# A change to a kernel

A Trainium2 kernel in Tile for eight cores. Each change is traced through the code before it is run; then its result is given, and at the end why.

## The inputs

From the reference program:

~~~python
kernel_name = 'mk_macaron_d1_jaxref_r4_ecf8da'
~~~

The reference program's inputs, by name, type and shape, before any split over the cores:

~~~text
L0_attn_x: bfloat16 [2, 1024, 512]
L0_attn_w_q: bfloat16 [512, 512]
L0_attn_w_k: bfloat16 [512, 512]
L0_attn_w_v: bfloat16 [512, 512]
L0_attn_w_o: bfloat16 [512, 512]
L0_ffn_weight: bfloat16 [512, 512]
L0_ffn_bias: bfloat16 [512]
L0_ffn_ln_gamma: bfloat16 [512]
L0_ffn_ln_beta: bfloat16 [512]
~~~

## The kernel

This version passes the check below.

~~~python
import numpy as np
import ml_dtypes
import concourse.bass as bass
import concourse.tile as tile
from concourse import mybir
from concourse.libnrt import ArmIdentity
from concourse.kernels.custom_comms.operand import get_peer_info
BF = mybir.dt.bfloat16
F32 = mybir.dt.float32
I16 = mybir.dt.int16
I32 = mybir.dt.int32
AF = mybir.ActivationFunctionType
AL = mybir.AluOpType
AX = mybir.AxisListType
ET = mybir.EngineType
SHIFT = 35.0
L_LO = 1e-25
L_HI = 1e33
LN_EPS = 1e-5
EPS_LL = 1e-10 / (1.0 + 1e-5)
HALF_LL = 0.5 * (1.0 + 1e-5) ** -0.5
SLOT = (0, 2, 1, 3)
SCALE = float(1.0 / np.sqrt(32.0))
def input_shard_spec():
    heads = (("core_b", "hbm"), None)
    return {
        "L0_attn_x": ("core_a", None, None),
        "L0_attn_w_q": heads,
        "L0_attn_w_k": heads,
        "L0_attn_w_v": heads,
    }
def _constants():
    ident = np.eye(128, dtype=np.float32)
    rot = np.zeros((128, 128), np.float32)
    for p in range(128):
        if p % 32 < 16:
            rot[p + 16, p] = -1.0
        else:
            rot[p - 16, p] = 1.0
    t = np.arange(1024, dtype=np.float32)
    inv = (1.0 / 10000.0 ** (np.arange(0, 32, 2, dtype=np.float32) / np.float32(32))).astype(np.float32)
    fr = np.outer(t, inv)
    emb = np.concatenate([fr, fr], -1)
    cos = np.tile(np.cos(emb).T, (4, 1))
    sin = np.tile(np.sin(emb).T, (4, 1))
    bf = ml_dtypes.bfloat16
    return (
        np.concatenate([ident, rot], 1).astype(bf),
        np.concatenate([cos, sin], 1).astype(np.float32),
    )
_BY = {}
for _k in range(128):
    _a = ArmIdentity(_k, n=128)
    _BY[_a.logical] = _a
def _peer(arm, r):
    dst = _BY[arm.logical - arm.logical % 8 + r].pa
    return get_peer_info(arm.pa, dst)
def kernel(tc, ins, outs):
    nc = tc.nc
    ident_np, trig_np = _constants()
    cst_d = nc.inline_tensor(ident_np, name="cst_tab")
    trig_d = nc.inline_tensor(trig_np, name="trig_tab")
    x_d = ins["L0_attn_x"][0]
    out_d = outs[0]
    with (
        tc.sbuf_pool(name="cpool", bufs=1) as cp,
        tc.sbuf_pool(name="wpool", bufs=1) as wp,
        tc.sbuf_pool(name="stat", bufs=4) as sp,
        tc.sbuf_pool(name="work", bufs=3) as wk,
        tc.sbuf_pool(name="probs", bufs=4) as pb,
        tc.psum_pool(name="psum", bufs=2) as pp,
    ):
        gat = [cp.tile([128, 4, 4, 128], BF, name="gat0"), cp.tile([128, 2, 4, 4, 64], BF, name="gat1")]
        PW = [128, 64, 64]
        crecv = [cp.tile([128, 4, PW[p]], BF, name=f"crecv{p}") for p in range(3)]
        yrecv = [cp.tile([PW[p], 8, 512], BF, name=f"yrecv{p}") for p in range(3)]
        frecv = cp.tile([1, 8, 16], F32, name="frecv")
        crecv_x = cp.tile([128, 4, 256], BF, name="crecv_x")
        yrecv_x = cp.tile([128, 8, 2, 512], BF, name="yrecv_x")
        pid = nc.sync.partition_id()
        with tc.collective(
            replica_groups=[list(range(8))],
            shared_outs=[b[:] for b in (*gat, *crecv, *yrecv, frecv, crecv_x, yrecv_x)],
            sems=17,
        ) as cc:
            g_sem, c_sem, y_sem = cc.sems[0:2], cc.sems[2:5], (cc.sems[5:7], cc.sems[7:9], cc.sems[9:11])
            f_sem, cx_sem, yx_sem, g2_sem, g3_sem = cc.sems[11], cc.sems[12], cc.sems[13:15], cc.sems[15], cc.sems[16]
            def group_send(jobs, with_flag=False):
                total, ftotal = {}, set()
                for arm in tc.SwitchCoreId([ET.Pool], n=128):
                    me = arm.logical % 8
                    g, j = me // 4 * 4, me % 4
                    order = (j ^ 2, j ^ 3, j ^ 1, j) if SLOT[j] < 2 else (j ^ 1, j, j ^ 2, j ^ 3)
                    for k, (dst_of, src_of, recvs) in enumerate(jobs):
                        for r in order:
                            info = _peer(arm, g + r)
                            sem = next(sem for sem, senders, _ in recvs if j in senders)
                            cc.remote_dma(
                                dst_of(j), src_of(r), remote_sem=sem,
                                pid=info.peer_pid, routing_id=info.peer_routing_id,
                                dma_engine_mask=info.peer_dma_mask,
                            )
                        for q, (_, senders, _) in enumerate(recvs):
                            inc = sum(
                                bin(_peer(_BY[arm.logical - me + g + x], me).peer_dma_mask).count("1") for x in senders
                            )
                            total.setdefault((k, q), set()).add(inc)
                    if with_flag:
                        finc = 0
                        for r in range(8):
                            info = _peer(arm, r)
                            cc.remote_dma(
                                frecv[:, me, :], flag[:], remote_sem=f_sem, pid=info.peer_pid,
                                routing_id=info.peer_routing_id, dma_engine_mask=info.peer_dma_mask,
                            )
                            finc += bin(_peer(_BY[arm.logical - me + r], me).peer_dma_mask).count("1")
                        ftotal.add(finc)
                for k, (_, _, recvs) in enumerate(jobs):
                    for q, (sem, _, bufs) in enumerate(recvs):
                        assert len(total[k, q]) == 1, total
                        cc.wait_inc(sem, total[k, q].pop(), acquire=bufs, expected_ns=2200)
                if with_flag:
                    assert len(ftotal) == 1, ftotal
                    cc.wait_inc(f_sem, ftotal.pop(), acquire=[frecv[:]], expected_ns=2200)
            region = tc.manual_schedule(engines={ET.PE, ET.Activation, ET.DVE})
            region.__enter__()
            wf = wp.tile([128, 4, 512], BF, name="wf")
            wv_ = ins["L0_ffn_weight"].rearrange("(o p) f -> p o f", p=128)
            cst = cp.tile([128, 256], BF, name="cst")
            nc.scalar.dma_start(out=wf[:, 0:2, :], in_=wv_[:, 0:2, :])
            nc.scalar.dma_start(out=wf[:, 2:4, :], in_=wv_[:, 2:4, :])
            nc.scalar.dma_start(out=cst[:], in_=cst_d[:, :])
            nc.scalar.preload_act_table_set("natural_log_exp_and_others")
            xs = cp.tile([128, 2, 512], BF, name="xs")
            j = pid % 4
            nc.sync.dma_start(out=xs[:, 0, :], in_=x_d[bass.ds((j % 2) * 256 + (j // 2) * 128, 128), :])
            nc.sync.dma_start(out=xs[0:64, 1, :], in_=x_d[bass.ds(j * 64 + 512, 64), :])
            nc.sync.dma_start(out=xs[64:128, 1, :], in_=x_d[bass.ds(j * 64 + 768, 64), :])
            gb = cp.tile([8, 128], BF, name="gb")
            nc.sync.dma_start(out=gb[0:4, :], in_=ins["L0_ffn_ln_gamma"].rearrange("(a p) -> a p", p=128))
            nc.sync.dma_start(out=gb[4:8, :], in_=ins["L0_ffn_ln_beta"].rearrange("(a p) -> a p", p=128))
            brow0 = cp.tile([1, 512], BF, name="brow0")
            nc.sync.dma_start(out=brow0[:], in_=ins["L0_ffn_bias"].rearrange("(a p) -> a p", a=1))
            wqkv = wp.tile([128, 3, 512], BF, name="wqkv")
            for i, n in enumerate(("L0_attn_w_k", "L0_attn_w_q", "L0_attn_w_v")):
                nc.sync.dma_start(out=wqkv[:, i, :], in_=ins[n][:, :])
            trig = cp.tile([128, 2, 1024], F32, name="trig")
            tv = trig_d[:, :].rearrange("p (a t) -> p a t", a=2)
            wo = wp.tile([128, 4, 512], BF, name="wo")
            nc.sync.dma_start(out=trig[:, :, 0:512], in_=tv[:, :, 0:512])
            nc.sync.dma_start(out=wo[:], in_=ins["L0_attn_w_o"].rearrange("(o p) f -> p o f", p=128))
            nc.sync.dma_start(out=trig[:, :, 512:1024], in_=tv[:, :, 512:1024])
            ident = cst[:, 0:128]
            rot = cst[:, 128:256]
            ones_f = cp.tile([128, 128], F32, name="ones_f")
            nc.vector.memset(ones_f[:], 1.0)
            ones_b = cp.tile([128, 128], BF, name="ones_b")
            nc.vector.memset(ones_b[:], 1.0)
            warm = cp.tile([128, 512], BF, name="warm_rhs")
            nc.vector.memset(warm[:], 0.0)
            eps_ll = cp.tile([128, 1], F32, name="eps_ll")
            nc.vector.memset(eps_ll[:], EPS_LL)
            eps_ln = cp.tile([128, 1], F32, name="eps_ln")
            nc.vector.memset(eps_ln[:], LN_EPS)
            nshift = cp.tile([128, 1], F32, name="nshift")
            nc.vector.memset(nshift[:], -SHIFT)
            mrow = cp.tile([128, 2, 128], BF, name="mrow")
            nc.gpsimd.memset(mrow[:], 0.0)
            nc.gpsimd.memset(mrow[:, 0, 64:128], 1.0)
            nc.gpsimd.memset(mrow[:, 1, 0:64], -1.0e30)
            vaug = cp.tile([128, 8, 4, 33], BF, name="vaug")
            nc.gpsimd.memset(vaug[:, :, :, 32:33], 1.0)
            def moments(src):
                n = src.shape[0]
                st = sp.tile([n, 6], F32, name="st", tag=f"st{n}")
                mv = sp.tile([n, 2], F32, name="mv", tag=f"mv{n}")
                nc.vector.bn_stats(st[:], src)
                nc.vector.bn_aggr(mv[:], st[:])
                return mv
            def rstd(mv, eps):
                n = mv.shape[0]
                rs = sp.tile([n, 1], F32, name="rs", tag=f"rs{n}")
                lnv = sp.tile([n, 1], F32, name="lnv", tag=f"lnv{n}")
                nc.scalar.activation(lnv[:], mv[:, 1:2], AF.Ln, bias=eps[0:n])
                nc.scalar.activation(rs[:], lnv[:], AF.Exp, scale=-0.5)
                return rs
            def ln_stats(src, eps):
                mv = moments(src)
                return mv, rstd(mv, eps)
            def dummy(n, where=None):
                if where is None:
                    where = pp.tile([128, 512], F32, name="warm", tag="big")[:]
                for _ in range(n):
                    nc.tensor.matmul(where, ones_b[:], warm[:], start=True, stop=True)
            def normed(src, mv, rs, tag):
                n = src.shape[0]
                xn = wk.tile([n, 512], BF, name="xn", tag=f"{tag}{n}", bufs=2)
                nc.vector.tensor_scalar(
                    out=xn[:], in0=src, scalar1=mv[:, 0:1], scalar2=rs[:], op0=AL.subtract, op1=AL.mult
                )
                return xn
            def transposed(xn, tag="m"):
                n = xn.shape[0]
                ps = pp.tile([128, 4, n], BF, name="t_ps", tag=tag)
                for ft in range(4):
                    nc.tensor.transpose(ps[:, ft, :], xn[:, ft * 128 : ft * 128 + 128], ident[0:n, 0:n])
                return ps
            def parts(xn, split, tag="m"):
                n = xn.shape[0]
                out = []
                for a, b in ((0, split), (split, 4)):
                    ps = pp.tile([128, b - a, n], BF, name="t_ps", tag=tag)
                    for ft in range(a, b):
                        nc.tensor.transpose(ps[:, ft - a, :], xn[:, ft * 128 : ft * 128 + 128], ident[0:n, 0:n])
                    out.append(ps)
                return out
            def normed_parts(src, mv, rs, split, tag):
                n = src.shape[0]
                xn = wk.tile([n, 512], BF, name="xn", tag=f"{tag}{n}", bufs=2)
                for c in (slice(0, 128 * split), slice(128 * split, 512)):
                    nc.vector.tensor_scalar(
                        out=xn[:, c], in0=src[:, c], scalar1=mv[:, 0:1], scalar2=rs[:], op0=AL.subtract, op1=AL.mult
                    )
                return xn
            brow = cp.tile([1, 512], BF, name="brow")
            nc.gpsimd.tensor_scalar(out=brow[:], in0=brow0[:], scalar1=0.5, scalar2=None, op0=AL.mult)
            asum = cp.tile([128, 3], F32, name="asum")
            junk = [wk.tile([128, 1024], BF, name=f"junk{i}", tag=f"junk{i}", bufs=1) for i in range(2)]
            wt_ps = []
            def w_transposes(os_):
                for o in os_:
                    for ft in range(4):
                        nc.tensor.transpose(
                            wt_ps[ft // 2][:, ft % 2, o * 128 : o * 128 + 128],
                            wf[:, o, ft * 128 : ft * 128 + 128], ident,
                        )
            def xt_evac(xt_ps):
                xt = wk.tile([128, 4, 128], BF, name="xt", tag="xt", bufs=2)
                for ft in range(4):
                    nc.scalar.activation(
                        xt[:, ft, :], xt_ps[:, ft, :], AF.Identity, scale=gcol[:, ft : ft + 1],
                        bias=gcol[:, 4 + ft : 5 + ft],
                    )
                return xt
            def ffn1(t, xt):
                for ft in range(4):
                    nc.tensor.matmul(ys[t][:], xt[:, ft, :], wt[:, ft, :], start=False, stop=(ft == 3))
            wti = wp.tile([128, 4, 512], I16, name="wti")
            wt = wp.tile([128, 4, 512], BF, name="wt")
            wT = wp.tile([128, 3, 4, 128], BF, name="wT")
            wR = wp.tile([128, 2, 4, 128], BF, name="wR")
            x1 = cp.tile([128, 2, 512], BF, name="x1")
            xn2t = [cp.tile([128, 4, 128], BF, name="xn2t0"), cp.tile([128, 2, 4, 64], BF, name="xn2t1")]
            g_job = [
                (lambda s: gat[0][:, SLOT[s]], lambda r: xn2t[0][:],
                 [(g_sem[0], (0, 2), [gat[0][:, 0:2]]), (g2_sem, (1, 3), [gat[0][:, 2:4]])]),
                (lambda s: gat[1][:, 0, s], lambda r: xn2t[1][:, 0], [(g_sem[1], range(4), [gat[1][:, 0]])]),
                (lambda s: gat[1][:, 1, s], lambda r: xn2t[1][:, 1], [(g3_sem, range(4), [gat[1][:, 1]])]),
            ]
            def rotated(i):
                src = wT[:, i].rearrange("p f (h a k) -> p (f h) a k", a=2, k=16)
                dst = wR[:, i].rearrange("p f (h a k) -> p (f h) a k", a=2, k=16)
                nc.vector.tensor_scalar(
                    out=dst[:, :, 0, :], in0=src[:, :, 1, :], scalar1=-1.0, scalar2=None, op0=AL.mult
                )
                nc.vector.tensor_copy(dst[:, :, 1, :], src[:, :, 0, :])
            ys = [pp.tile([128, 512], F32, name="y", tag="o") for _ in range(2)]
            spare = ys[1][:]
            dummy(7, spare)
            wt_ps += [pp.tile([128, 2, 512], BF, name="wt_ps", tag="big") for _ in range(2)]
            nc.scalar.activation(
                junk[0][:], wf[:, 0:2, :].rearrange("p a f -> p (a f)"), AF.Abs, accum_out=asum[:, 0:1]
            )
            nc.scalar.activation(junk[1][:, 0:512], wf[:, 2, :], AF.Abs, accum_out=asum[:, 1:2])
            nc.vector.tensor_reduce(
                out=asum[:, 2:3], in_=wf[:, 3, :], axis=AX.X, op=AL.add, apply_absolute_value=True
            )
            w_transposes((0, 1))
            mv0, rs0 = ln_stats(xs[:, 0, :], eps_ll)
            tot = pp.tile([128, 4], F32, name="tot", tag="m")
            nc.tensor.matmul(tot[:, 0:3], ones_f[:], asum[:], start=True, stop=True)
            w_transposes((2, 3))
            winv = cp.tile([128, 3], F32, name="winv")
            nc.vector.tensor_reduce(out=winv[:, 2:3], in_=tot[:, 0:3], axis=AX.X, op=AL.add)
            nc.vector.tensor_scalar(
                out=winv[:, 0:1], in0=winv[:, 2:3], scalar1=float(1.0 / (512 * 512)), scalar2=1e-5,
                op0=AL.mult, op1=AL.add,
            )
            nc.vector.reciprocal(winv[:, 1:2], winv[:, 0:1])
            gb_ps = pp.tile([128, 8], BF, name="gb_ps", tag="m")
            nc.tensor.transpose(gb_ps[:], gb[:], cst[0:8, 0:8])
            nc.tensor.matmul(ys[0][:], ident, xs[:, 0, :], start=True, stop=False)
            gcol = cp.tile([128, 8], F32, name="gcol")
            nc.vector.tensor_scalar(out=gcol[:, 0:4], in0=gb_ps[:, 0:4], scalar1=HALF_LL, scalar2=None, op0=AL.mult)
            nc.vector.tensor_scalar(out=gcol[:, 4:8], in0=gb_ps[:, 4:8], scalar1=0.5, scalar2=None, op0=AL.mult)
            for ft in range(2, 4):
                nc.scalar.activation(wti[:, ft, :], wt_ps[1][:, ft % 2, :], AF.Copy, scale=winv[:, 1:2])
            xn = normed(xs[:, 0, :], mv0, rs0, "xn")
            for ft in range(2):
                nc.vector.tensor_scalar(
                    out=wti[:, ft, :], in0=wt_ps[0][:, ft, :], scalar1=winv[:, 1:2], scalar2=None, op0=AL.mult,
                )
            dummy(1, spare)
            xt_ps = parts(xn, 2)
            dummy(4, spare)
            nc.tensor.matmul(ys[0][:], ones_b[0:1, :], brow[:], start=False, stop=False)
            def clip(ft):
                nc.vector.tensor_scalar(
                    out=wt[:, ft, :], in0=wti[:, ft, :], scalar1=-1.0, scalar2=1.0, op0=AL.max, op1=AL.min
                )
            xt = wk.tile([128, 4, 128], BF, name="xt", tag="xt", bufs=2)
            for ft in range(2):
                nc.scalar.activation(
                    xt[:, ft, :], xt_ps[0][:, ft, :], AF.Identity, scale=gcol[:, ft : ft + 1],
                    bias=gcol[:, 4 + ft : 5 + ft],
                )
            clip(0)
            clip(1)
            for ft in range(2, 4):
                nc.vector.tensor_scalar(
                    out=xt[:, ft, :], in0=xt_ps[1][:, ft - 2, :], scalar1=gcol[:, ft : ft + 1],
                    scalar2=gcol[:, 4 + ft : 5 + ft], op0=AL.mult, op1=AL.add,
                )
            clip(2)
            clip(3)
            dummy(1, spare)
            for ft in range(4):
                nc.tensor.matmul(ys[0][:], xt[:, ft, :], wt[:, ft, :], start=False, stop=(ft == 3))
            w_ps = pp.tile([128, 4, 4, 128], BF, name="w_ps", tag="big")
            for i in range(3):
                for ft in range(4):
                    nc.tensor.transpose(w_ps[:, i, ft, :], wqkv[:, i, ft * 128 : ft * 128 + 128], ident)
            woT = wp.tile([128, 4, 512], BF, name="woT")
            woC = wp.tile([128, 4, 512], BF, name="woC")
            x1C = cp.tile([128, 512], BF, name="x1C")
            wtg = wp.tile([128, 4, 512], BF, name="wtg")
            bcol = cp.tile([128, 4, 128], BF, name="bcol")
            nc.gpsimd.tensor_copy(
                bcol[:], gcol[:, 4:8].rearrange("p (a b) -> p a b", b=1).to_broadcast([128, 4, 128])
            )
            zb = cp.tile([128, 512], F32, name="zb")
            def prep_wo(half):
                w_ps = pp.tile([128, 2, 512], BF, name="wo_ps", tag="m")
                for o in range(4):
                    for f in range(2):
                        ft = 2 * half + f
                        nc.tensor.transpose(
                            w_ps[:, f, o * 128 : o * 128 + 128], wo[:, o, ft * 128 : ft * 128 + 128], ident
                        )
                return half, w_ps
            def evac_wo(state):
                half, w_ps = state
                nc.vector.tensor_copy(woT[:, 2 * half : 2 * half + 2, :], w_ps[:])
            def mean_wo():
                cm_ps = pp.tile([128, 4], F32, name="cm_ps", tag="m")
                for ft in range(4):
                    for o in range(4):
                        nc.tensor.matmul(
                            cm_ps[:, ft : ft + 1], wo[:, o, ft * 128 : ft * 128 + 128], ones_b[:, 0:1],
                            start=(o == 0), stop=(o == 3),
                        )
                cm = sp.tile([128, 4], F32, name="cm")
                nc.vector.tensor_scalar(out=cm[:], in0=cm_ps[:], scalar1=1.0 / 512, scalar2=None, op0=AL.mult)
                return cm
            mv1 = moments(xs[:, 1, :])
            rs1 = rstd(mv1, eps_ll)
            mv2 = moments(ys[0][:])
            xn = normed(xs[:, 1, :], mv1, rs1, "xn")
            nc.scalar.copy(wT[:, 0], w_ps[:, 0])
            rs2 = rstd(mv2, eps_ln)
            xn2 = normed_parts(ys[0][:], mv2, rs2, 3, "xn2")
            xt_ps = transposed(xn, "big")
            xt = wk.tile([128, 4, 128], BF, name="xt", tag="xt", bufs=2)
            def xt_part(fts):
                for ft in fts:
                    nc.scalar.activation(
                        xt[:, ft, :], xt_ps[:, ft, :], AF.Identity, scale=gcol[:, ft : ft + 1],
                        bias=gcol[:, 4 + ft : 5 + ft],
                    )
            xt_part((0, 1))
            dummy(2, spare)
            xt2_ps = parts(xn2, 3)
            nc.scalar.copy(xn2t[0][:, 0:3, :], xt2_ps[0][:])
            xt_part((2, 3))
            nc.vector.tensor_copy(xn2t[0][:, 3:4, :], xt2_ps[1][:])
            group_send(g_job[0:1])
            nc.tensor.matmul(ys[1][:], ident, xs[:, 1, :], start=True, stop=False)
            nc.tensor.matmul(ys[1][:], ones_b[0:1, :], brow[:], start=False, stop=False)
            w0 = prep_wo(0)
            ffn1(1, xt)
            nc.vector.tensor_copy(wT[:, 1], w_ps[:, 1])
            rotated(0)
            nc.scalar.copy(wT[:, 2], w_ps[:, 2])
            nc.scalar.copy(x1[:, 0, :], ys[0][:])
            def centre_wo(cm):
                for ft in range(4):
                    nc.vector.tensor_scalar(
                        out=woC[:, ft, :], in0=woT[:, ft, :], scalar1=cm[:, ft : ft + 1], scalar2=None,
                        op0=AL.subtract,
                    )
            def centre_x1():
                mv = moments(x1[:, 1, :])
                nc.vector.tensor_scalar(
                    out=x1C[:], in0=x1[:, 1, :], scalar1=mv[:, 0:1], scalar2=None, op0=AL.subtract
                )
            def prep_weight():
                for ft in range(4):
                    nc.vector.tensor_scalar(
                        out=wtg[:, ft, :], in0=wt[:, ft, :], scalar1=gcol[:, ft : ft + 1], scalar2=None, op0=AL.mult
                    )
            def prep_bias(z_ps, fts):
                if z_ps is None:
                    z_ps = pp.tile([128, 512], F32, name="z_ps", tag="m")
                    nc.tensor.matmul(z_ps[:], ones_b[0:1, :], brow[:], start=True, stop=False)
                for ft in fts:
                    nc.tensor.matmul(z_ps[:], bcol[:, ft, :], wt[:, ft, :], start=False, stop=(ft == 3))
                if 3 in fts:
                    nc.vector.tensor_copy(zb[:], z_ps[:])
                return z_ps
            rotated(1)
            evac_wo(w0)
            mv3 = moments(ys[1][:])
            rs3 = rstd(mv3, eps_ln)
            nmr = sp.tile([128, 1], F32, name="nmr")
            nc.vector.tensor_scalar(
                out=nmr[:], in0=mv3[:, 0:1], scalar1=rs3[:], scalar2=-1.0, op0=AL.mult, op1=AL.mult
            )
            xn2b = wk.tile([128, 512], BF, name="xn", tag="xn2128", bufs=2)
            nc.scalar.activation(xn2b[:], ys[1][:], AF.Identity, scale=rs3[:], bias=nmr[:])
            def send_tile1():
                xt2_ps = transposed(xn2b, "o")
                for k in range(2):
                    nc.scalar.copy(xn2t[1][:, k], xt2_ps[:, :, 64 * k : 64 * k + 64])
                nc.scalar.copy(x1[:, 1, :], ys[1][:])
                group_send(g_job[1:3])
            qk = [cp.tile([128, 1024], BF, name="kT"), cp.tile([128, 1024], BF, name="qT")]
            kT, qT = qk
            pend = {}
            def proj(which, g):
                ps = pp.tile([128, 2, 256], F32, name="pj", tag="m" if g else "big")
                for a, w in enumerate((wT,) if g else (wT, wR)):
                    for ft in range(4):
                        if g < 2:
                            tok = gat[0][:, 2 * g : 2 * g + 2, ft, :]
                        else:
                            tok = gat[1][:, g - 2, :, ft, :]
                        nc.tensor.matmul(ps[:, a, :], w[:, which, ft, :], tok, start=(ft == 0), stop=(ft == 3))
                if g:
                    sb = wk.tile([128, 256], BF, name="pj_sb", tag="pj_sb")
                    if g == 1:
                        nc.scalar.copy(sb[:], ps[:, 0, :])
                    else:
                        nc.vector.tensor_copy(sb[:], ps[:, 0, :])
                    pend[which, g] = (ps, sb)
                else:
                    pend[which, g] = (ps, None)
            def rope(which, g):
                ps, sb = pend.pop((which, g))
                cs = slice(256 * g, 256 * g + 256)
                if sb is not None:
                    nc.tensor.matmul(ps[:, 1, :], rot, sb[:], start=True, stop=True)
                tmp = wk.tile([128, 2, 256], F32, name="tmp", tag="tmp")
                nc.vector.tensor_tensor(out=tmp[:], in0=ps[:, 0:2, :], in1=trig[:, :, cs], op=AL.mult)
                eng = nc.gpsimd if which == 0 else nc.vector
                eng.tensor_tensor(out=qk[which][:, cs], in0=tmp[:, 0, :], in1=tmp[:, 1, :], op=AL.add)
            def vproj(g, n=2):
                ps = pp.tile([128, 4, 128], F32, name="vps", tag="o" if g < 2 else "m")
                for k in range(n):
                    for ft in range(4):
                        if g < 2:
                            nc.tensor.matmul(
                                ps[:, k, :], gat[0][:, 2 * g + k, ft, :], wT[:, 2, ft, :],
                                start=(ft == 0), stop=(ft == 3),
                            )
                            continue
                        for b in range(2):
                            nc.tensor.matmul(
                                ps[64 * b : 64 * b + 64, k, :],
                                gat[1][:, g - 2, 2 * k + b, ft, :],
                                wT[:, 2, ft, :], start=(ft == 0), stop=(ft == 3),
                            )
                eng = nc.scalar.copy if g < 2 else nc.vector.tensor_copy
                eng(vaug[:, 2 * g : 2 * g + n, :, 0:32], ps[:, 0:n, :].rearrange("p k (h d) -> p k h d", h=4))
            PIECES = [[(0, 1), (2, 3)], [(4, 5)], [(6, 7)]]
            ctxT = [cp.tile([128, 256 * len(g)], BF, name=f"ctxT{p}") for p, g in enumerate(PIECES)]
            CHUNKS = {
                (0, 1): [[0, 1]], (2, 3): [[0, 1], [2, 3]], (4, 5): [[0, 1], [2, 3], [4, 5]],
                (6, 7): [[0, 1], [2, 3], [4, 5], [6, 7]],
            }
            UNITS = [(grp, kts, pair) for grp in CHUNKS for kts in CHUNKS[grp] for pair in range(2)]
            o_tiles = {}
            probs = {}
            def scores(i):
                grp, kts, pair = UNITS[i]
                s_ps = pp.tile([128, 2, 512], F32, name="s_ps", tag="big")
                segs = []
                col = 0
                for kt in kts:
                    qs = [q for q in grp if q >= kt]
                    n = 128 * len(qs)
                    for hh in range(2):
                        h = 2 * pair + hh
                        hp = slice(32 * h, 32 * h + 32)
                        kc = kT[hp, kt * 128 : kt * 128 + 128]
                        c0, q0 = col, qs[0] * 128
                        if kt in grp:
                            nc.tensor.matmul(
                                s_ps[:, hh, col : col + 128], mrow[hp.start : hp.start + 1, 0, :],
                                mrow[hp.start : hp.start + 1, 1, :], start=True, stop=False,
                            )
                            nc.tensor.matmul(
                                s_ps[:, hh, col : col + 128], kc, qT[hp, q0 : q0 + 128], start=False, stop=True
                            )
                            c0, q0 = c0 + 128, q0 + 128
                        if c0 < col + n:
                            nc.tensor.matmul(
                                s_ps[:, hh, c0 : col + n], kc, qT[hp, q0 : (qs[-1] + 1) * 128], start=True, stop=True
                            )
                    for q in qs:
                        segs.append((kt, q, col))
                        col += 128
                pt = pb.tile([128, 2, 512], BF, name="pt", tag="pt")
                nc.scalar.activation(pt[:, :, 0:col], s_ps[:, :, 0:col], AF.Exp, bias=nshift[:], scale=SCALE)
                probs[i] = (pt, segs)
            def open_bank(grp):
                if grp not in o_tiles:
                    bank = pp.tile([128, 512], F32, name="o_ps", tag="o")
                    o_tiles[grp] = [bank[:, 0:264].rearrange("p (a h d) -> p a h d", a=2, h=4), 0, bank]
            def weigh(i):
                grp, kts, pair = UNITS[i]
                open_bank(grp)
                o_ps = o_tiles[grp][0]
                total = 4 * sum(q + 1 for q in grp)
                pt, segs = probs.pop(i)
                for kt, q, c0 in segs:
                    for hh in range(2):
                        h = 2 * pair + hh
                        k = o_tiles[grp][1]
                        nc.tensor.matmul(
                            o_ps[:, grp.index(q), h, :], pt[:, hh, c0 : c0 + 128], vaug[:, kt, h, :],
                            start=(k == 0), stop=(k == total - 1),
                        )
                        o_tiles[grp][1] += 1
            def keep_warm(grp, n):
                open_bank(grp)
                for _ in range(n):
                    nc.tensor.matmul(
                        o_tiles[grp][2][:, 264:512], ones_b[:], warm[:, 0:248], start=o_tiles[grp][1] == 0,
                        stop=o_tiles[grp][1] == 0,
                    )
            def to_ctx(cq, dst, split=1):
                n = cq.shape[1]
                c_ps = pp.tile([128, n, 128], BF, name="c_ps", tag="m")
                for i in range(n):
                    nc.tensor.transpose(c_ps[:, i, :], cq[:, i, :], ident)
                if split == 2:
                    nc.vector.tensor_copy(dst, c_ps[:, 0, :].rearrange("p (a t) -> p a t", a=2))
                else:
                    nc.vector.tensor_copy(dst.rearrange("p (n t) -> p n t", n=n), c_ps[:])
            eq = cp.tile([128, 4, 8], BF, name="eq")
            flag = cp.tile([1, 16], F32, name="flag")
            def normalise(k):
                grp = (2 * k, 2 * k + 1)
                o_ps = o_tiles[grp][0]
                ls = o_ps[:, :, :, 32:33]
                lc = sp.tile([128, 2, 4, 1], F32, name="lc", tag="lc")
                nc.vector.tensor_scalar(out=lc[:], in0=ls, scalar1=L_HI, scalar2=L_LO, op0=AL.min, op1=AL.max)
                rl = sp.tile([128, 2, 4, 1], F32, name="rl", tag="rl")
                nc.vector.reciprocal(rl[:], lc[:])
                cq = wk.tile([128, 2, 4, 32], BF, name="cq", tag="cq")
                nc.vector.tensor_tensor(
                    out=cq[:], in0=o_ps[:, :, :, 0:32], in1=rl[:].to_broadcast([128, 2, 4, 32]), op=AL.mult
                )
                nc.vector.tensor_tensor(
                    out=eq[:, k].rearrange("p (a b c) -> p a b c", a=2, c=1), in0=lc[:], in1=ls, op=AL.is_equal
                )
                pend["n", k] = cq
            def context(k):
                cq = pend.pop(("n", k))
                p = max(k - 1, 0)
                to_ctx(
                    cq[:].rearrange("p a h d -> p a (h d)"),
                    ctxT[p][:, 256 * (k % 2) : 256 * (k % 2) + 256] if p == 0 else ctxT[p][:],
                )
            def exact():
                ctx_x = cp.tile([128, 4, 256], BF, name="ctx_x")
                for q in range(8):
                    cqs = wk.tile([128, 1, 128], BF, name="cqs", tag="cqs", bufs=2)
                    nk = 128 * (q + 1)
                    qc = slice(128 * q, 128 * q + 128)
                    for h in range(4):
                        hp = slice(32 * h, 32 * h + 32)
                        s2 = pp.tile([128, 1024], F32, name="s2", tag="big")
                        for k0 in range(0, nk, 512):
                            k1 = min(k0 + 512, nk)
                            nc.tensor.matmul(s2[:, k0:k1], qT[hp, qc], kT[hp, k0:k1], start=True, stop=True)
                        mx = sp.tile([128, 3], F32, name="mx", tag="mx", bufs=2)
                        nc.vector.memset(mx[:, 1:2], -3.0e38)
                        nc.vector.tensor_reduce(out=mx[:, 0:1], in_=s2[:, 0 : nk - 64], axis=AX.X, op=AL.max)
                        nc.vector.tensor_reduce(
                            out=mx[64:128, 1:2], in_=s2[64:128, nk - 64 : nk], axis=AX.X, op=AL.max
                        )
                        nc.vector.tensor_tensor(out=mx[:, 2:3], in0=mx[:, 0:1], in1=mx[:, 1:2], op=AL.max)
                        dg = wk.tile([128, 128], BF, name="dg", tag="dg", bufs=2)
                        nc.vector.tensor_scalar(
                            out=dg[:], in0=ident, scalar1=mx[:, 2:3], scalar2=-1.0, op0=AL.mult, op1=AL.mult
                        )
                        st = pp.tile([128, 1024], F32, name="sT", tag="big")
                        for kt in range(q + 1):
                            kc = slice(128 * kt, 128 * kt + 128)
                            if kt == q:
                                nc.tensor.matmul(st[:, kc], mrow[hp.start : hp.start + 1, 0, :], mrow[hp.start : hp.start + 1, 1, :], start=True, stop=False)
                            nc.tensor.matmul(st[:, kc], kT[hp, kc], qT[hp, qc], start=kt != q, stop=False)
                            nc.tensor.matmul(st[:, kc], ones_b[:], dg[:], start=False, stop=True)
                        pt = pb.tile([128, 1024], BF, name="ptx", tag="pt")
                        nc.scalar.activation(pt[:, 0:nk], st[:, 0:nk], AF.Exp, scale=SCALE)
                        o2 = pp.tile([128, 33], F32, name="o2", tag="m")
                        for kt in range(q + 1):
                            nc.tensor.matmul(
                                o2[:], pt[:, 128 * kt : 128 * kt + 128], vaug[:, kt, h, :],
                                start=(kt == 0), stop=(kt == q),
                            )
                        r2 = sp.tile([128, 1], F32, name="r2", tag="r2", bufs=2)
                        nc.vector.reciprocal(r2[:], o2[:, 32:33])
                        nc.vector.tensor_scalar(
                            out=cqs[:, 0, hp], in0=o2[:, 0:32], scalar1=r2[:], scalar2=None, op0=AL.mult
                        )
                    if q < 4:
                        to_ctx(cqs[:], ctx_x[:, SLOT[q], 0:128])
                    else:
                        r, col = 2 * (q % 2), 128 + 64 * (q // 2 - 2)
                        to_ctx(cqs[:], ctx_x[:, r : r + 2, col : col + 64], split=2)
                return ctx_x
            def piece_job(p):
                w = PW[p]
                def mine(r):
                    r = r if p else SLOT[r]
                    return ctxT[p][:, r * w : r * w + w]
                return (lambda s: crecv[p][:, s, :], mine, [(c_sem[p], range(4), [crecv[p][:]])])
            def project(cr, sel, t, part, o=None):
                n = cr.shape[2]
                if part == 0:
                    o = pp.tile([n, 512], F32, name="op", tag="m")
                    if sel is not None:
                        nc.tensor.matmul(o[:], sel, x1[:, t, :], start=True, stop=False)
                for s in ((0, 1), (2, 3))[part] if sel is None else ((0,), (1, 2, 3))[part]:
                    nc.tensor.matmul(o[:], cr[:, s, :], woT[:, s, :], start=sel is None and s == 0, stop=(s == 3))
                return o
            def tail_moments(o, t):
                x2 = wk.tile([128, 512], BF, name="x2", tag="x2", bufs=2)
                nc.vector.tensor_tensor(out=x2[:], in0=o[:], in1=x1[:, t, :], op=AL.add)
                mv = moments(x2[:])
                x2z = wk.tile([128, 512], F32, name="x2z", tag="x2z", bufs=2)
                nc.gpsimd.tensor_tensor(out=x2z[:], in0=x2[:], in1=zb[:], op=AL.add)
                return x2, x2z, mv
            def tail_norm(state):
                x2, x2z, mv = state
                return x2z, normed(x2[:], mv, rstd(mv, eps_ll), "xn")
            def tail_in(state):
                x2z, xn = state
                y = pp.tile([128, 512], F32, name="y2", tag="o")
                xt_ps = transposed(xn)
                xt = wk.tile([128, 4, 128], BF, name="xt", tag="xt", bufs=2)
                nc.vector.tensor_copy(xt[:], xt_ps[:])
                return x2z, y, xt
            def tail_mm(state, fts):
                x2z, y, xt = state
                for ft in fts:
                    nc.tensor.matmul(y[:], xt[:, ft, :], wtg[:, ft, :], start=(ft == 0), stop=(ft == 3))
            def tail_out(state):
                x2z, y, xt = state
                yo = wk.tile([128, 512], BF, name="yo", tag="yo128", bufs=2)
                nc.vector.tensor_tensor(out=yo[:], in0=y[:], in1=x2z[:], op=AL.add)
                return yo
            def project_of(p, part, o=None):
                return project(crecv[p], None if p == 0 else cst[:, 64 * (p - 1) : 64 * p], min(p, 1), part, o)
            def centred(p):
                xT = wk.tile([128, 4, 64], BF, name="xT", tag="xT", bufs=2)
                sq = wk.tile([128, 4, 64], BF, name="sq", tag="sq", bufs=2)
                sel = cst[:, 64 * (p - 1) : 64 * p]
                x_ps = []
                for hf in range(2):
                    ps = pp.tile([128, 2, 64], F32, name="x_ps", tag="big")
                    for f in range(2):
                        cs = slice(128 * (2 * hf + f), 128 * (2 * hf + f) + 128)
                        nc.tensor.matmul(ps[:, f, :], x1C[:, cs], sel, start=True, stop=False)
                        for r in range(4):
                            nc.tensor.matmul(ps[:, f, :], woC[:, r, cs], crecv[p][:, r, :], start=False, stop=(r == 3))
                    x_ps.append(ps)
                for k in range(2):
                    nc.scalar.activation(sq[:, 2 * k : 2 * k + 2, :], x_ps[k][:], AF.Square)
                    nc.vector.tensor_copy(xT[:, 2 - 2 * k : 4 - 2 * k, :], x_ps[1 - k][:])
                return xT, sq
            def row_scale(sq):
                v_ps = pp.tile([64, 1], F32, name="v_ps", tag="o")
                for ft in range(4):
                    nc.tensor.matmul(v_ps[:], sq[:, ft, :], ones_b[:, 0:1], start=(ft == 0), stop=(ft == 3))
                lnv = sp.tile([64, 1], F32, name="lnv", tag="lnv64")
                rs = sp.tile([64, 1], F32, name="rs", tag="rs64")
                nc.scalar.activation(lnv[:], v_ps[:], AF.Ln, scale=1.0 / 512, bias=eps_ll[0:64])
                nc.scalar.activation(rs[:], lnv[:], AF.Exp, scale=-0.5)
                return rs
            def ffn2(xT, rs, o):
                z = wk.tile([64, 512], F32, name="z", tag="z", bufs=2)
                nc.vector.tensor_tensor(out=z[:], in0=o[:], in1=zb[0:64, :], op=AL.add)
                yo = wk.tile([64, 512], BF, name="yo", tag="yo64", bufs=2)
                y = [pp.tile([64, 256], F32, name="y2", tag="o") for _ in range(2)]
                for hf in range(2):
                    c = slice(256 * hf, 256 * hf + 256)
                    for ft in (2, 3, 0, 1):
                        nc.tensor.matmul(y[hf][:], xT[:, ft, :], wtg[:, ft, c], start=(ft == 2), stop=(ft == 1))
                    nc.vector.scalar_tensor_tensor(
                        out=yo[:, c], in0=y[hf][:], scalar=rs[:], in1=z[:, c], op0=AL.mult, op1=AL.add
                    )
                return yo
            def send_out(p, yo):
                for arm in tc.SwitchCoreId([ET.Pool, ET.SP], n=128):
                    me = arm.logical % 8
                    info = _peer(arm, 0)
                    slot = me if p else me // 4 * 4 + SLOT[me % 4]
                    if me:
                        cc.remote_dma(
                            yrecv[p][:, slot, :], yo[:], remote_sem=y_sem[p][me // 4], pid=info.peer_pid,
                            routing_id=info.peer_routing_id, dma_engine_mask=info.peer_dma_mask,
                        )
                    else:
                        t0 = (0, 512, 768)[p]
                        nc.sync.dma_start(out=out_d[0, t0 : t0 + PW[p], :], in_=yo[:])
            def store_out(p, batches=(0, 1)):
                w = PW[p]
                t0 = (0, 512, 768)[p]
                for arm in tc.SwitchCoreId([ET.Pool, ET.SP], n=128):
                    if arm.logical % 8:
                        continue
                    for b in batches:
                        lo = 1 - b
                        inc = sum(
                            bin(_peer(_BY[arm.logical + 4 * b + r], 0).peer_dma_mask).count("1")
                            for r in range(lo, 4)
                        )
                        got = yrecv[p][:, 4 * b + lo : 4 * b + 4, :]
                        cc.wait_inc(y_sem[p][b], inc, acquire=[got])
                        nc.sync.dma_start(
                            out=out_d[b, t0 + lo * w : t0 + 4 * w, :].rearrange("(j p) f -> p j f", p=w), in_=got
                        )
            H = {}
            fill = {
                0: lambda: (proj(0, 2), proj(1, 2)),
                1: lambda: (rope(0, 2), rope(1, 2)),
                2: lambda: (normalise(0), keep_warm((2, 3), 3)),
                3: lambda: (vproj(2), keep_warm((2, 3), 1)),
                4: lambda: (context(0), proj(0, 3)),
                5: lambda: (proj(1, 3), normalise(1)),
                6: lambda: (rope(0, 3), rope(1, 3), keep_warm((4, 5), 2)),
                7: lambda: prep_bias(None, range(4)),
                8: lambda: (context(1), group_send([piece_job(0)]), vproj(3), prep_weight()),
                9: lambda: evac_wo(prep_wo(1)),
                10: lambda: (H.update(a=project_of(0, 0)), centre_wo(mean_wo())),
                11: lambda: (project_of(0, 1, H["a"]), normalise(2), H.update(a=tail_moments(H["a"], 0))),
                12: lambda: (context(2), group_send([piece_job(1)]), centre_x1(), keep_warm((6, 7), 3)),
                13: lambda: (H.update(a=tail_norm(H["a"])), keep_warm((6, 7), 3)),
                14: lambda: keep_warm((6, 7), 4),
                15: lambda: H.update(a=tail_in(H["a"])),
                16: lambda: tail_mm(H["a"], (0, 1)),
                17: lambda: (tail_mm(H["a"], (2, 3)), send_out(0, tail_out(H["a"]))),
                18: lambda: keep_warm((6, 7), 1),
            }
            proj(0, 0)
            proj(1, 0)
            rope(0, 0)
            rope(1, 0)
            proj(0, 1)
            proj(1, 1)
            send_tile1()
            scores(0)
            rope(0, 1)
            scores(1)
            rope(1, 1)
            vproj(0, 4)
            for i in range(len(UNITS)):
                if i + 2 < len(UNITS):
                    scores(i + 2)
                weigh(i)
                fill.get(i, lambda: None)()
            normalise(3)
            xB, sqB = centred(1)
            oB = project_of(1, 0)
            context(3)
            group_send([piece_job(2)])
            store_out(0)
            project_of(1, 1, oB)
            cnt = pp.tile([1, 32], F32, name="cnt", tag="o")
            nc.tensor.matmul(cnt[:], ones_b[:, 0:1], eq[:].rearrange("p a b -> p (a b)"), start=True, stop=True)
            bad = sp.tile([1, 1], F32, name="bad")
            nc.vector.tensor_reduce(out=bad[:], in_=cnt[:], axis=AX.X, op=AL.add)
            nc.vector.tensor_scalar(
                out=flag[:], in0=bad[:].to_broadcast([1, 16]), scalar1=4095.5, scalar2=None, op0=AL.is_lt
            )
            group_send([], with_flag=True)
            rsB = row_scale(sqB)
            send_out(1, ffn2(xB, rsB, oB))
            store_out(1)
            xC, sqC = centred(2)
            anybad = sp.tile([1, 1], F32, name="anybad")
            nc.vector.tensor_reduce(
                out=anybad[:], in_=frecv[:].rearrange("p a b -> p (a b)"), axis=AX.X, op=AL.add
            )
            flag_i = sp.tile([1, 1], I32, name="flag_i")
            nc.vector.tensor_copy(flag_i[:], anybad[:])
            oC = project_of(2, 0)
            project_of(2, 1, oC)
            rsC = row_scale(sqC)
            send_out(2, ffn2(xC, rsC, oC))
            store_out(2)
            v = nc.values_load(flag_i[:])
            with tc.If(v > 0):
                ctx_x = exact()
                group_send([(lambda s: crecv_x[:, s, :], lambda r: ctx_x[:, r, :], [(cx_sem, range(4), [crecv_x[:]])])])
                y_x = cp.tile([128, 2, 512], BF, name="y_x")
                for t in range(2):
                    cr = crecv_x[:, :, 128 * t : 128 * t + 128]
                    o = project(cr, None, t, 0)
                    project(cr, None, t, 1, o)
                    st = tail_in(tail_norm(tail_moments(o, t)))
                    tail_mm(st, range(4))
                    yt = tail_out(st)
                    nc.vector.tensor_copy(y_x[:, t, :], yt[:])
                for arm in tc.SwitchCoreId([ET.Pool, ET.SP], n=128):
                    me = arm.logical % 8
                    info = _peer(arm, 0)
                    cc.remote_dma(
                        yrecv_x[:, me], y_x[:], remote_sem=yx_sem[me // 4], pid=info.peer_pid,
                        routing_id=info.peer_routing_id, dma_engine_mask=info.peer_dma_mask,
                    )
                    if me == 0:
                        for b in range(2):
                            inc = sum(
                                bin(_peer(_BY[arm.logical + 4 * b + r], 0).peer_dma_mask).count("1")
                                for r in range(4)
                            )
                            got = yrecv_x[:, 4 * b : 4 * b + 4]
                            cc.wait_inc(yx_sem[b], inc, acquire=[got])
                            for r in range(4):
                                t0 = 128 * SLOT[r]
                                nc.sync.dma_start(out=out_d[b, t0 : t0 + 128, :], in_=got[:, r, 0, :])
                            for t0, rows in ((512, 0), (768, 64)):
                                nc.sync.dma_start(
                                    out=out_d[b, t0 : t0 + 256, :].rearrange("(j p) f -> p j f", p=64),
                                    in_=got[rows : rows + 64, :, 1, :],
                                )
            region.__exit__(None, None, None)
~~~

## The check

Each version is built for the chip and then run in the instruction-level simulator with its race detector on. The run must end, and the outputs must be finite and agree with the reference within bounds. A version can fail by a data race, a semaphore race, a deadlock, NaN or inf, wrong values, a read of memory that it has not written, or a refusal by the build. The simulator fills memory that was never written with NaN and refuses most reads of bytes that still belong to an earlier tile. Tile gives a tile its slot at its first write; tiles of one tag take their slots in the order in which the code first writes them, while other ready work may be reordered; a deadlock over slots is found when the kernel is built. The race detector takes semaphore waits and drains, with what follows from them, as order. Queue order serves between TensorE's matmuls and transposes, except in the row-tile case below; on another engine it does not order a compute instruction's write after an earlier compute instruction's read, whatever the distance. It also counts as data races, when nothing orders them, two engines on one PSUM bank and 32-partition quadrant, reads included; two matmuls from different row tiles of one tiling mode into one bank and quadrant; and two Pool instructions in which different Q7 cores both read or both write the same 16 partitions, the cores being counted from each operand's start partition. A wait on an engine's compute instruction covers its earlier compute instructions. Most reads of SBUF or PSUM bytes last written under another tensor's name are refused, padding included.

## Change 1, to the kernel above

~~~diff
--- before.py
+++ after.py
@@ -650,14 +650,14 @@
                 x2 = wk.tile([128, 512], BF, name="x2", tag="x2", bufs=2)
                 nc.vector.tensor_tensor(out=x2[:], in0=o[:], in1=x1[:, t, :], op=AL.add)
                 mv = moments(x2[:])
+                return x2, mv
+            def tail_norm(state):
+                x2, mv = state
+                return x2, normed(x2[:], mv, rstd(mv, eps_ll), "xn")
+            def tail_in(state):
+                x2, xn = state
                 x2z = wk.tile([128, 512], F32, name="x2z", tag="x2z", bufs=2)
                 nc.gpsimd.tensor_tensor(out=x2z[:], in0=x2[:], in1=zb[:], op=AL.add)
-                return x2, x2z, mv
-            def tail_norm(state):
-                x2, x2z, mv = state
-                return x2z, normed(x2[:], mv, rstd(mv, eps_ll), "xn")
-            def tail_in(state):
-                x2z, xn = state
                 y = pp.tile([128, 512], F32, name="y2", tag="o")
                 xt_ps = transposed(xn)
                 xt = wk.tile([128, 4, 128], BF, name="xt", tag="xt", bufs=2)
@@ -674,7 +674,7 @@
                 return yo
             def project_of(p, part, o=None):
                 return project(crecv[p], None if p == 0 else cst[:, 64 * (p - 1) : 64 * p], min(p, 1), part, o)
-            def centred(p):
+            def centred(p, eng=nc.vector.tensor_copy):
                 xT = wk.tile([128, 4, 64], BF, name="xT", tag="xT", bufs=2)
                 sq = wk.tile([128, 4, 64], BF, name="sq", tag="sq", bufs=2)
                 sel = cst[:, 64 * (p - 1) : 64 * p]
@@ -689,7 +689,7 @@
                     x_ps.append(ps)
                 for k in range(2):
                     nc.scalar.activation(sq[:, 2 * k : 2 * k + 2, :], x_ps[k][:], AF.Square)
-                    nc.vector.tensor_copy(xT[:, 2 - 2 * k : 4 - 2 * k, :], x_ps[1 - k][:])
+                    eng(xT[:, 2 - 2 * k : 4 - 2 * k, :], x_ps[1 - k][:])
                 return xT, sq
             def row_scale(sq):
                 v_ps = pp.tile([64, 1], F32, name="v_ps", tag="o")
@@ -747,20 +747,20 @@
             fill = {
                 0: lambda: (proj(0, 2), proj(1, 2)),
                 1: lambda: (rope(0, 2), rope(1, 2)),
-                2: lambda: (normalise(0), keep_warm((2, 3), 3)),
-                3: lambda: (vproj(2), keep_warm((2, 3), 1)),
-                4: lambda: (context(0), proj(0, 3)),
-                5: lambda: (proj(1, 3), normalise(1)),
-                6: lambda: (rope(0, 3), rope(1, 3), keep_warm((4, 5), 2)),
-                7: lambda: prep_bias(None, range(4)),
-                8: lambda: (context(1), group_send([piece_job(0)]), vproj(3), prep_weight()),
-                9: lambda: evac_wo(prep_wo(1)),
-                10: lambda: (H.update(a=project_of(0, 0)), centre_wo(mean_wo())),
+                2: lambda: (normalise(0), keep_warm((2, 3), 2)),
+                3: lambda: vproj(2),
+                4: lambda: context(0),
+                5: lambda: (proj(0, 3), normalise(1)),
+                6: lambda: proj(1, 3),
+                7: lambda: (rope(0, 3), rope(1, 3)),
+                8: lambda: (context(1), group_send([piece_job(0)]), evac_wo(prep_wo(1))),
+                9: lambda: (vproj(3), prep_weight()),
+                10: lambda: H.update(a=project_of(0, 0)),
                 11: lambda: (project_of(0, 1, H["a"]), normalise(2), H.update(a=tail_moments(H["a"], 0))),
-                12: lambda: (context(2), group_send([piece_job(1)]), centre_x1(), keep_warm((6, 7), 3)),
-                13: lambda: (H.update(a=tail_norm(H["a"])), keep_warm((6, 7), 3)),
-                14: lambda: keep_warm((6, 7), 4),
-                15: lambda: H.update(a=tail_in(H["a"])),
+                12: lambda: (context(2), group_send([piece_job(1)]), centre_x1(), H.update(z=prep_bias(None, (0,)))),
+                13: lambda: (H.update(a=tail_norm(H["a"])), prep_bias(H["z"], (1, 2))),
+                14: lambda: (prep_bias(H["z"], (3,)), H.update(cm=mean_wo())),
+                15: lambda: (H.update(a=tail_in(H["a"])), centre_wo(H["cm"])),
                 16: lambda: tail_mm(H["a"], (0, 1)),
                 17: lambda: (tail_mm(H["a"], (2, 3)), send_out(0, tail_out(H["a"]))),
                 18: lambda: keep_warm((6, 7), 1),
@@ -783,7 +783,7 @@
                 weigh(i)
                 fill.get(i, lambda: None)()
             normalise(3)
-            xB, sqB = centred(1)
+            xB, sqB = centred(1, nc.scalar.copy)
             oB = project_of(1, 0)
             context(3)
             group_send([piece_job(2)])
~~~

### Trace

1. Hunks in order.
 - `tail_moments`, `tail_norm`, `tail_in`: the Pool add into `x2z` (tag x2z, bufs 2) moves from `tail_moments` to `tail_in`; the state tuples become (x2, mv), then (x2, xn).
 - `centred`: gains an `eng` parameter for the PSUM to `xT` copy. The call for p=1 passes `nc.scalar.copy`; p=2 keeps the Vector default.
 - `fill` 2 to 10: fewer `keep_warm` calls. `proj(0, 3)` goes from 4 to 5, `proj(1, 3)` from 5 to 6, the ropes from 6 to 7, `prep_wo(1)`/`evac_wo` from 9 to 8, and `vproj(3)`/`prep_weight` from 8 to 9. Tag m is touched.
 - `fill` 7, 10 and 12 to 15: `prep_bias` is split over 12, 13 and 14 with one z_ps tile in tag m; `mean_wo` moves to 14 and `centre_wo` to 15; `keep_warm((6, 7), …)` disappears from 12 to 14.

2. Unit numbers. `UNITS` holds 2 units for (0,1), 4 for (2,3), 6 for (4,5) and 8 for (6,7): indices 0-1, 2-5, 6-11 and 12-19. Trip i issues `scores(i + 2)`, `weigh(i)`, then fill i. Does a score read kT or qT columns 768:1024 before they are written? Group (6,7) is first scored at unit 12, issued in trip 10, and the ropes for g=3 are in fill 7. They write `qk[which][:, cs]` with cs = 768:1024, so the writer comes first. The Pool half (which == 0) is a producer that Tile makes the PE wait for.

3. Does `weigh` read `vaug` before `vproj(3)`? Tiles kt 6 and 7 occur only in chunk [6, 7] of group (6,7), units 18 and 19. `vproj(3)` in fill 9 precedes both. `vproj(2)` stays in fill 3, and kt 4, 5 first appear in units 10 and 11.

4. Tag m has two slots, and PE, Activation and DVE run in written order, so a tile held across later allocations could deadlock the build. First writes from fill 0:
 - fill 0: pj(0,2), pj(1,2); both are freed by the ropes in fill 1.
 - fill 3: vps; fill 4: c_ps of `context(0)`. Each is evacuated in its own fill.
 - fill 5: pj(0,3), held; fill 6: pj(1,3), held. Fills 5 and 6 allocate nothing else in m, since `normalise(1)` has no PSUM tile.
 - fill 7: `rope(0, 3)` and `rope(1, 3)` write `ps[:, 1, :]` and read both halves, freeing both slots.
 - fill 8: c_ps of `context(1)`, then wo_ps; fill 9: vps.
 - fill 10: op, held into fill 11, where `tail_moments` reads it. Nothing in m comes between.
 - fill 12: c_ps of `context(2)`, evacuated, then z_ps, held.
 - fill 13: no allocation. Fill 14: the last z_ps matmul and `nc.vector.tensor_copy(zb[:], z_ps[:])`, then cm_ps in the other slot, whose c_ps reader was in fill 12.
 - fill 15: t_ps takes z_ps's slot after the zb copy, which stands earlier on DVE.
 There are never more than two live tiles, and no allocation waits on a reader written later.

5. Is the split z_ps accumulation broken by other matmuls between its parts? z_ps is [128, 512] F32, 2 KiB, one whole bank. The Trainium skill's PSUM page says a `first_mm` matmul clears written bits only in its own bank and quadrants. The matmuls between fills 12 and 14 go to s_ps (big) and the o bank, so z_ps keeps its bits. The starting matmul with `brow` covers all 512 columns; ft 0, then 1 and 2, then 3 add with start=False, and stop comes at ft 3. Calls with (0,) and (1, 2) skip the copy by `if 3 in fts`. The sum is the same, in the same order.

6. Who writes `zb` before it is read? The only writer is now fill 14. The readers are the Pool add in `tail_in` (fill 15), `ffn2` after the loop, and the `If` block. Left in `tail_moments` at fill 11, the add would have read unwritten memory; the moved line prevents that. `bcol`, `wt` and `brow` date from the prologue.

7. The moved Pool add now stands after `group_send([piece_job(1)])` in fill 12. Can a wait on Pool form a cycle between cores? Each core issues its piece 1 sends before its wait, and those sends need only `context(2)`, which depends on nothing in `tail_in`. `send_out(0)` needs `yo`, hence x2z, hence at worst a completed piece 1. No piece 1 send depends on any `send_out`, and core 0's `store_out(0)` is after the loop. The wait graph has no cycle, even if the wait blocks Pool.

8. Add operands: x2 is BF in SBUF, zb and x2z are F32 in SBUF, and all start at partition 0 with 128 rows; Pool touches no PSUM. x2 now lives until fill 15, and its tag has two slots with no second x2 before the `If`. `tail_out` still unpacks (x2z, y, xt), which `tail_in` still returns. The `If` loop calls the same chain with matching tuples, and its two trips fit bufs=2.

9. `woC` and `woT`. `project_of(0, 0)` in fill 10 reads `woT[:, s, :]`; half 0 came in the prologue and half 1 in fill 8. `centre_wo(H["cm"])` in fill 15 reads woT and cm, written in fill 14; `woC` is first read by `centred(1)` after the loop. `H["cm"]` and `H["z"]` are set by earlier fills, and the lambdas read them only when called. `wtg` is written in fill 9 and read in fill 16.

10. `centred(1, nc.scalar.copy)`: ScalarE now does Square of x_ps[0], copy of x_ps[1], Square of x_ps[1], copy of x_ps[0]. Could two engines meet on a bank? The Vector reader is gone for p=1, leaving one reading engine on those banks. The PSUM page lets ScalarE read PSUM, the output is bf16 in SBUF, and the form matches `nc.scalar.copy(sb[:], ps[:, 0, :])`. For p=2 Vector still crosses with ScalarE, a pair that Tile tracks by bank.

11. Removed `keep_warm` calls. They write columns 264:512 of an o bank, which nobody reads. Could one of them have opened a bank first? `weigh(2)`, `weigh(6)` and `weigh(12)` each open theirs before the fill runs. The remaining call at 18 has a count above 0, so start=False and the context bits in that bank are not cleared.

12. Tag o: y2 in fill 16 needs a slot while the (6,7) bank is live. The (4,5) bank's last reader is `normalise(2)` in fill 11, so the slot is free. `normalise(1)` in fill 5 follows `weigh(5)`, the last unit of (2,3), and frees its slot before the (6,7) bank opens at `weigh(12)`.

13. Weighing: no remote semaphore count, shape or tile size changes. The riskiest new access is the Pool read of `zb` in `tail_in`, closed by `prep_bias(H["z"], (3,))` in fill 14 standing before fill 15. Next is z_ps held over three fills, closed by the slot count in step 4. No fault is found, so the forecast is a pass; what is left is risk in unseen builder scheduling of Pool.

Verdict before the run: it passes the check (chance of passing: 93 in 100).

### Result

The version passed the check.

## Why change 1 passed

A near version deadlocked:

~~~text
concourse.bass_interp.DeadlockException: Deadlock detected!
Tile c_ps_2211 (needed by I-2212, InstMatmult from kernel.py::555) is waiting for a slot of tag 'm' of pool 'psum' (bufs=2); all of that tag's slots are held by pj_2159, pj_2189.
If the tiles on a line above must be live at the same time, raise bufs= for their tag or give some of them another tag.
Core 0, ins I-2213, InstMatmult from kernel.py::555 deadlocked waiting for instruction I-2212, InstMatmult from kernel.py::555 to start in instruction I-2213
Core 0, ins I-2214, InstTensorCopy from kernel.py::559 deadlocked waiting for instruction I-2213, InstMatmult from kernel.py::555 to complete in instruction I-2214
[cut]
~~~

From that version to this one:

~~~diff
--- before.py
+++ after.py
@@ -753,6 +753,6 @@
                 5: lambda: (proj(0, 3), normalise(1)),
                 6: lambda: proj(1, 3),
-                7: lambda: (context(1), group_send([piece_job(0)]), rope(0, 3), rope(1, 3)),
-                8: lambda: evac_wo(prep_wo(1)),
+                7: lambda: (rope(0, 3), rope(1, 3)),
+                8: lambda: (context(1), group_send([piece_job(0)]), evac_wo(prep_wo(1))),
                 9: lambda: (vproj(3), prep_weight()),
                 10: lambda: H.update(a=project_of(0, 0)),
~~~

Tag m is `pp.tile(..., tag="m")` in a pool with `bufs=2`. `proj(0, 3)` in fill 5 and `proj(1, 3)` in fill 6 each leave a `pj` tile open, and only `rope(0, 3)` and `rope(1, 3)` finish with them: the rotation matmul writes `ps[:, 1, :]`, then Vector reads `ps[:, 0:2, :]`. Until then both slots are taken, so no other m tile may be written first.

In this version fill 7 is `(rope(0, 3), rope(1, 3))`, and `context(1)` waits until fill 8. Its `c_ps` then finds free slots.

The near version put `context(1)` ahead of the ropes in fill 7. The message names the result: `c_ps_2211`, needed by I-2212, waits while the slots are held by `pj_2159` and `pj_2189`, which are the two g = 3 projections. The region is `tc.manual_schedule` over PE, Activation and DVE, so the rotation matmuls stand behind the waiting transposes on PE, and the slots never come free. The rule, two slots per tag, is in the code and the message.

The split bias also holds: the `zb` copy in fill 14 precedes `tail_in` in fill 15. The build of the near version found the cycle, so that version gives no program.

On a chip. No chip run of this version is shown, and a pass in the simulator leaves that open.

The trace in hindsight. The forecast was right, and step 4 decided it: its fill-by-fill count of tag m has fills 5 and 6 holding two `pj` tiles, the ropes of fill 7 freeing both, and `c_ps` only in fill 8.

Step 11 is false in "The remaining call at 18": two calls remain, `keep_warm((2, 3), 2)` in fill 2 and the one in fill 18. The conclusion stands, since `weigh(2)` has already counted 4 segments times 2 heads, 8 matmuls, so start is False there too.

Step 7 guessed "even if the wait blocks Pool". By default `cc.wait_inc` executes nothing and holds no engine, so that doubt falls away. The pass also settles the unseen-scheduling doubt of step 13 for this build.

To carry over. When work is moved between fills under a manual schedule, list the live tiles of each two-slot PSUM tag in written order, and check that, wherever both slots are held, the readers of one of the held tiles stand before the next tile's first write.
